# A change to a kernel

A Trainium2 kernel in raw Bass. Each change is traced through the code before it is run; then its result is given, and at the end why.

## The inputs

From the reference program:

~~~python
kernel_name = 'mk_seq_postln_d1_jaxref_r2_810fc7'
_drawn_inputs = setup_inputs
def setup_inputs(seed: int=0):
    np.random.seed(seed)
    _w = jnp.asarray
    def _L0_attn_setup():
        import jax, jax.numpy as jnp
        import numpy as np
        NUM_HEADS = 16
        key = jax.random.key(seed)
        kx, kq, kk, kv = jax.random.split(key, 4)
        N, S, D = (2, 2048, 512)
        scale = 1.0 / np.sqrt(D)
        x = jax.random.normal(kx, (N, S, D), dtype=jnp.float32)
        Wq = jax.random.normal(kq, (D, D), dtype=jnp.float32) * scale
        Wk = jax.random.normal(kk, (D, D), dtype=jnp.float32) * scale
        Wv = jax.random.normal(kv, (D, D), dtype=jnp.float32) * scale
        return {'x': x, 'Wq': Wq, 'Wk': Wk, 'Wv': Wv}
    _L0_attn_in = _L0_attn_setup()
    def _L0_ffn_setup():
        import jax, jax.numpy as jnp
        import numpy as np
        MAX_VAL = 100.0
        key = jax.random.key(seed)
        k1, k2, k3 = jax.random.split(key, 3)
        B, S, D_IN, D_OUT = (4, 4096, 512, 512)
        x = jax.random.normal(k1, (B, S, D_IN), dtype=jnp.float32)
        weights = jax.random.normal(k2, (D_OUT, D_IN), dtype=jnp.float32)
        scale = jnp.ones((D_OUT,), dtype=jnp.float32)
        bias = jax.random.normal(k3, (D_OUT,), dtype=jnp.float32)
        return {'x': x, 'weights': weights, 'scale': scale, 'bias': bias}
    _L0_ffn_in = _L0_ffn_setup()
    _d = {'L0_attn_x': _L0_attn_in['x'], 'L0_attn_Wq': _L0_attn_in['Wq'], 'L0_attn_Wk': _L0_attn_in['Wk'], 'L0_attn_Wv': _L0_attn_in['Wv'], 'L0_ffn_weights': _L0_ffn_in['weights'], 'L0_ffn_scale': _L0_ffn_in['scale'], 'L0_ffn_bias': _L0_ffn_in['bias']}
    _x0 = _d['L0_attn_x']
    _d['L0_attn_x'] = jax.random.normal(jax.random.fold_in(jax.random.key(seed), 1), (4, 2048, 512), dtype=_x0.dtype)
    del _x0
    return _d
def setup_inputs(seed=0):
    import zlib
    import numpy as np
    out = dict(_drawn_inputs(seed))
    spreads = {'L0_ffn_scale': (1.0, 0.2)}
    factors = {}
    for name, (base, spread) in spreads.items():
        noise = np.random.default_rng([zlib.crc32(name.encode()), seed]).standard_normal(out[name].shape)
        drawn = base * np.exp(spread * noise) if base else spread * noise
        out[name] = jnp.asarray(drawn.astype(out[name].dtype))
    for name, factor in factors.items():
        out[name] = (out[name] * factor).astype(out[name].dtype)
    return out
~~~

## The kernel

This version passes the check below. Parts that the changes do not touch are left out, as marked.

~~~python
# ... lines 1 to 5 stand in the diff
BF16 = mybir.dt.bfloat16
FP16 = mybir.dt.float16
INT32 = mybir.dt.int32
ALU = mybir.AluOpType
ACT = mybir.ActivationFunctionType
AX = mybir.AxisListType
P = 128
N, S, D = 4, 2048, 512
H, HD = 16, 32
G = P // HD
NG = H // G
DC = D // P
BLK = 512
TPB = BLK // P
NBLK = N * S // BLK
QB = S // BLK
KT = S // P
ITEMS = N * NG
SCALE = float(HD) ** -0.5
EPS = 1e-5
MAX_VAL = 100.0
# ... lines 27 to 38 left out
P_RING = 8
SLOTS = 3
LAG = 2
DEN_TILES = (8, 10, 12, 13)
DEN_EDGES = (0, 128, 256, 384, BLK)
OUT_AFTER = 2
DEN_AFTER = 13
def project(nc, ctx, dram, args, banks, ffn, early):
    xT, WT, WfT, scale, bias = args
    wf_hi, wf_lo, bias_ones, bias_rows, wf_scaled = ffn
    rows16, v_keys, v_out = early.rows16, early.v_keys, early.v_out
    def sb(name, shape, dt):
        return ctx.enter_context(nc.sbuf_tensor(name, shape, dt))
    def sem(name):
        return ctx.enter_context(nc.semaphore(name))
    w_in = rows16[:].bitcast(FP32).rearrange("p s h t -> p (s h t)").rearrange("p (m c d) -> p m c d", m=4, c=DC)
    q_rows, k_rows = rows16[0:KROWS, 0], rows16[0:KROWS, 1]
    ident = sb("ident", [P, P], FP32)
# ... lines 57 to 59 left out
    x_in = sb("x_in", [P, DC, BLK], FP32)
# ... lines 61 to 66 left out
    norms = sb("norms", [P, 2, NBLK], FP32)
# ... lines 68 to 110 left out
    NQK = 2 * NG
# ... lines 112 to 117 left out
    block = ctx.enter_context(nc.Block())
    @block.sync
    def _(sp):
        for c in range(DC):
            sp.dma_start(x_in[:, c, :], xT[0, :, c, :]).then_inc(s_first[c], 16)
        for c in range(DC):
            sp.dma_start(w_in[:, 1, c, :], WT[1, :, c, :]).then_inc(s_wk[c], 16)
        sp.dma_start(w_in[:, 2], WT[2]).then_inc(s_wv, 16)
        sp.wait_ge(s_xlo, DC)
        sp.dma_start(x_in[:], xT[1]).then_inc(s_x, 16)
        sp.dma_start(w_in[:, 3], WfT).then_inc(s_wf, 16)
        sp.dma_start(scale_b, scale.partition_broadcast(P)).then_inc(s_ffn, 16)
        for row in (0, HD):
            sp.dma_start(bias_in[row:row + 1, :], bias.partition_broadcast(1)).then_inc(s_ffn, 16)
        for b in range(NBLK):
            n, column = b // QB, b % QB * BLK
            if 0 < b < LASTB:
                sp.wait_ge(s_xlo, (b + 1) * DC)
                sp.dma_start(x_in[:], xT[b + 1]).then_inc(s_x, 16)
            if b == LASTB:
                sp.wait_ge(s_qst, 48 * b)
                sp.wait_ge(s_kst, 48 * b)
                sp.wait_ge(s_vst, 16 * b)
                sp.wait_ge(s_scaled, 1)
                sp.wait_ge(s_bias, 3)
                sp.wait_ge(s_wlo, 3 * DC)
                early.load_q(sp, 0, 0)
                early.load_k(sp, 0, 0)
                for c in range(QB):
                    early.load_v(sp, 0, 0, c)
            for first, name, store in ((0, "q", s_qst), (NG, "k", s_kst)):
                for part, src, made in (("_hi", qk_hi, s_lo), ("_lo", qk_lo, s_lo), ("_raw", qk_raw, s_raw)):
                    sp.wait_ge(made, b * NQK + first + NG)
                    sp.sem_inc(s_order, 1)
                    dst = dram[name + part][n, :, column:column + BLK].rearrange("(g p) t -> p g t", p=P)
                    sp.dma_start(dst, src[:, first:first + NG, :]).then_inc(store, 16)
            sp.wait_ge(s_hi, b * NP + NP)
            sp.dma_start(dram["v"][b].rearrange("(t p) d -> p t d", p=P), v_out[:]).then_inc(s_vst, 16)
        sp.wait_ge(s_qst, 48 * NBLK)
        sp.wait_ge(s_kst, 48 * NBLK)
    @block.gpsimd
    def _(pool):
        nc.gpsimd.memset(ident[:], 0.0).then_inc(s_const, 1)
        nc.gpsimd.memset(head_sum[:], 0.0).then_inc(s_const, 1)
        nc.gpsimd.memset(ones_row[:], 1.0).then_inc(s_const, 1)
        pool.wait_ge(s_const, 3)
        nc.gpsimd.affine_select(out=ident[:], in_=ident[:], compare_op=ALU.not_equal, fill=1.0, base=0,
                                pattern=[[-1, P]], channel_multiplier=1).then_inc(s_const, 1)
        for h in range(G):
            if h > 0:
                pool.wait_ge(s_hsum, h)
            cols = head_sum[HD * h:HD * h + HD, :].rearrange("p (r h) -> p h r", h=G)[:, h, :]
            nc.gpsimd.memset(cols, 1.0).then_inc(s_hsum, 1)
        pool.wait_ge(s_hsum, G)
        nc.gpsimd.memset(bias_ones[:].bitcast(FP32), 1.0).then_inc(s_bones, 1)
        pool.wait_ge(s_bones, 1)
        nc.gpsimd.memset(bias_rows[:].bitcast(FP32), 0.0).then_inc(s_bones, 1)
        pool.wait_ge(s_bones, 2)
        pool.wait_ge(s_wlo, 3 * DC)
        pool.wait_ge(s_scaled, 1)
        nc.gpsimd.memset(k_rows[3 * HD:KROWS], K_SHIFT).then_inc(early.s_krow, 1)
# ... lines 179 to 222 left out
        for pair in (range(NG, NG + 2), range(NG + 2, NQK)):
# ... lines 224 to 293 left out
    def _(dve):
# ... lines 295 to 342 left out
        nc.vector.tensor_scalar(bound_sq[:], banks[:, 7, 0:1], BOUND_SLACK, BOUND_SQ_MAX, ALU.mult, ALU.min).then_inc(s_limit, 1)
        nc.vector.tensor_scalar(exceeds[:, 0:1], banks[0:1, 7, 0:1], BOUND_SLACK, BOUND_SQ_MAX, ALU.mult, ALU.is_gt).then_inc(s_top, 1)
# ... lines 345 to 347 left out
        dve.wait_ge(s_bound, 1)
        nc.vector.tensor_scalar(shift[:], bound[:], -SHIFT / K_SHIFT, None, ALU.mult).then_inc(s_top, 1)
        dve.wait_ge(s_top, 7)
        dve.wait_ge(early.s_krow, 1)
# ... lines 352 to 358 stand in the diff
    def sb(name, shape, dt):
        return ctx.enter_context(nc.sbuf_tensor(name, shape, dt))
    def sem(name):
        return ctx.enter_context(nc.semaphore(name))
    q_rows, k_rows = rows16[0:KROWS, 0], rows16[0:KROWS, 1]
# ... lines 364 to 370 stand in the diff
    q_head = probs[0:HD, 0].rearrange("p h t -> p (h t)")
# ... lines 372 to 393 stand in the diff
    m_T = sem("m_T")
    m_neg = sem("m_neg")
    m_store = sem("m_store")
    m_ones = sem("m_ones")
    m_q = sem("m_q")
    m_k = [sem(f"m_k{c}") for c in range(2)]
    UNITS = 2 * KT
    ITEM_UNITS = QB * UNITS
    LAST = ITEMS - 1
# ... lines 403 to 405 left out
    def scores_of(phase, unit):
        slot = (phase * ITEM_UNITS + unit) % SLOTS
# ... lines 408 to 412 left out
    block = ctx.enter_context(nc.Block())
    @block.sync
    def _(sp):
        def store(it, qb):
            cols = slice(qb * BLK, (qb + 1) * BLK)
            sp.wait_ge(a_out, it * QB + qb + 1)
            dst = dram["attn"].rearrange("n (g p) t -> (n g) p t", p=P)[bass.ds(it, 1), :, cols]
            sp.dma_start(dst.rearrange("o p t -> (o p) t"), out_sb[:, qb % 2, :]).then_inc(a_store[qb % 2], 16)
# ... lines 421 to 433 stand in the diff
            with sp.Fori(0, N * H) as h:
                sp.wait_ge(m_neg, h + 1)
                for dst, part in ((q_head, "q_raw"), (k_head, "k_raw")):
                    rows = dram[part].rearrange("n (h r) t -> (n h) r t", r=HD)[bass.ds(h, 1)]
                    sp.dma_start(dst, rows.rearrange("o r t -> (o r) t")).then_inc(m_load, 16)
                sp.wait_ge(m_neg, h + 2)
                row = dram["shift"][bass.ds(h, 1)].rearrange("o (t p) -> (o t) p", p=P)
                sp.dma_start(row, max_neg[:]).then_inc(m_store, 16)
            sp.wait_ge(m_store, 16 * N * H + 16)
            sp.wait_ge(m_ones, 1)
            def exact_block(it, n, g, qb, start):
                st = it * QB + qb
                cols = slice(qb * BLK, (qb + 1) * BLK)
                if not start:
                    sp.wait_ge(a_score, st * UNITS)
                src = dram["q_raw"].rearrange("n (g h r) t -> (n g) r h t", g=NG, r=HD)[bass.ds(it, 1), :, :, cols]
# ... lines 450 to 452 left out
                for c in range(QB):
# ... lines 454 to 457 left out
                    src = dram["k_raw"].rearrange("n (g h r) t -> (n g) r h t", g=NG, r=HD)[bass.ds(it, 1), :, :, chunk]
# ... lines 459 to 463 left out
                    if c == 0 and qb >= 2:
                        store(it, qb - 2)
                    elif c == 0 and not (isinstance(it, int) and it == 0):
                        store(it - 1, qb - 2 + QB)
            exact_block(0, 0, 0, 0, True)
            for qb in range(1, QB):
                exact_block(0, 0, 0, qb, False)
            with sp.Fori(1, ITEMS) as it:
                n = sp.snap(it // NG)
# ... lines 473 to 481 stand in the diff
            for c in range(1, QB):
                load_q(sp, 0, c)
            with sp.Fori(0, LAST) as it:
                ahead = sp.snap(it + 1)
                n_ahead = sp.snap((it + 1) // NG)
                g_ahead = sp.snap((it + 1) % NG)
                for qb in range(QB):
                    st = it * QB + qb
                    if qb == QB - 1:
                        for c in range(QB):
                            sp.wait_ge(a_score, st * UNITS + 2 * TPB * (c + 1))
                            load_k(sp, ahead, c)
                            if c > 0:
                                sp.wait_ge(a_pv, st * KT + TPB * c + P_RING)
                                load_v(sp, n_ahead, g_ahead, c - 1)
                            if c == QB - 1:
                                store(it, qb - 1)
                    sp.wait_ge(a_score, st * UNITS + UNITS)
                    load_q(sp, ahead, qb)
                    if 0 < qb < QB - 1:
                        store(it, qb - 1)
# ... lines 503 to 513 stand in the diff
        nc.gpsimd.memset(ident2[:], 0.0).then_inc(m_id, 1)
        pool.wait_ge(m_id, 1)
# ... lines 516 to 522 stand in the diff
        def merge(it, qb, groups):
            st = it * QB + qb
            for g in groups:
                for pair, heads in enumerate(PAIRS):
                    pool.wait_ge(a_sum[pair], st * KT + EDGES[g + 1] + P_RING)
                    if g > 1:
                        pool.wait_ge(a_merge[qb % 2][pair], merged_after(it, qb, g - 1))
                    pool.sem_inc(a_order, 1)
                    pool.dma_start(total[:, qb % 2, heads], partial[:, g - 1, heads],
                                   accum_op=ALU.add).then_inc(a_merge[qb % 2][pair], 16)
        with pool.Fori(0, LAST) as it:
            for qb in range(QB):
# ... lines 535 to 543 stand in the diff
                pe.wait_ge(a_q[qb], it * FIRST_Q + FIRST_Q)
            if qb == 0 and kt % TPB == 0 and halves[0] == 0:
                pe.wait_ge(a_k[kt // TPB], it * FIRST_K + FIRST_K)
            for half in halves:
                unit = qb * UNITS + 2 * kt + half
                pe.wait_ge(a_prob, it * ITEM_UNITS + unit + 1)
                for i in range(2):
                    h = 2 * half + i
                    for c in range(G):
                        part = slice(HD * c, HD * c + HD)
                        keys = slice(kt * P + HD * c, kt * P + HD * c + HD)
                        last = nc.tensor.matmul(scores_of(phase, unit)[part, i, :], k_rows[:, h, keys],
                                                q_rows[:, h, qb * BLK:(qb + 1) * BLK], start=True, stop=True)
                last.then_inc(a_score, 1)
        def exact_scores(it, phase, qb, kt, halves=(0, 1)):
# ... lines 559 to 605 left out
        def steps(scores, it, phase, qb, tiles):
            for kt in tiles:
# ... lines 608 to 617 left out
                elif kt in DEN_TILES and not (isinstance(it, int) and it == 0):
                    denominators(it - 1, QB - 1, DEN_TILES.index(kt))
        def item(scores, it, phase):
            steps(scores, it, phase, 0, range(HEAD, KT))
            for qb in range(1, QB):
                steps(scores, it, phase, qb, range(KT))
            if it is not LAST:
                steps(scores, it + 1, phase + 1, 0, range(HEAD))
# ... lines 626 to 631 stand in the diff
            steps(scores, 0, 0, 0, range(HEAD))
            if scores is fast_scores:
                for it in range(LAST):
                    item(scores, it, it % SLOTS)
            else:
                with nc.Fori(0, LAST // SLOTS, engines=[pe.engine], hint_back_edge=True) as turn:
# ... lines 638 to 646 left out
        with pe.Else():
            pe.wait_ge(a_const, 1)
            pe.wait_ge(m_id, 2)
            with pe.Fori(0, N * H) as h:
                pe.wait_ge(m_load, h * 32 + 32)
                for t in range(KT):
                    pe.wait_ge(m_max, h * KT + t + 1)
                    if t == 0:
                        pe.wait_ge(m_neg, h + 1)
                    for kb in range(QB):
                        last = nc.tensor.matmul(banks[:, 4 * (t % 2) + kb, :], q_head[:, t * P:(t + 1) * P],
                                                k_head[:, kb * BLK:(kb + 1) * BLK], start=True, stop=True)
                    last.then_inc(m_score, 1)
                pe.wait_ge(m_max, h * KT + KT + 2)
                nc.tensor.transpose(banks[0:KT, 0, 0:P], maxima[:], ident2[:]).then_inc(m_T, 1)
# ... lines 662 to 671 stand in the diff
                for u in range(UNITS):
                    kt, half = divmod(u, 2)
                    act.wait_ge(a_score, st * UNITS + u + 1)
                    before = kt - P_RING if kt >= P_RING else max(v for v in range(KT) if v % P_RING == kt) - KT
                    if half == 0:
                        act.wait_ge(a_pv, st * KT + before + 1 + P_RING)
                    act.wait_ge(a_sum[half], st * KT + before + 1 + P_RING)
                    heads = slice(2 * half, 2 * half + 2)
                    nc.scalar.activation(probs[:, kt % P_RING, heads, :], scores_of(it % SLOTS, qb * UNITS + u), ACT.Exp,
# ... lines 681 to 690 stand in the diff
        with dve.If(needed > 0):
            dve.wait_ge(a_q[0], FIRST_Q)
            dve.wait_ge(a_k[0], FIRST_K)
            nc.vector.memset(k_exact[HD:HD + 1], 1.0).then_inc(m_ones, 1)
            with dve.Fori(0, N * H) as h:
                for t in range(KT):
                    dve.wait_ge(m_score, h * KT + t + 1)
# ... lines 698 to 710 left out
        def item(it, first):
            for qb in range(QB):
                st = it * QB + qb
                for kt in range(KT):
# ... lines 715 to 717 left out
                    for pair, heads in enumerate(PAIRS):
# ... lines 719 to 727 left out
                        else:
                            dve.wait_ge(a_sum[pair], st * KT + kt + P_RING)
                            nc.vector.tensor_tensor(into, into, probs[:, kt % P_RING, heads], ALU.add).then_inc(a_sum[pair], 1)
                    if kt == OUT_AFTER and not (first and qb == 0):
                        copy_out(st - 1, (qb - 1) % 2)
                    if kt == DEN_AFTER and not (first and qb == 0):
                        copy_den(st - 1, (qb - 1) % 2)
        for it in range(ITEMS):
# ... lines 736 to 742 stand in the diff
    def sem(name):
        return ctx.enter_context(nc.semaphore(name))
    PERIOD = 2 * TPB
# ... lines 746 to 773 stand in the diff
    f_attn = sem("f_attn")
    f_res = [sem("f_res1"), sem("f_res2")]
    f_stat = [sem("f_stat1"), sem("f_stat2")]
    f_order = sem("f_order")
    f_std = [sem("f_std1"), sem("f_std2")]
    f_rstd = [sem("f_rstd1"), sem("f_rstd2")]
    f_y = [sem("f_y1"), sem("f_y2")]
    f_yT = sem("f_yT")
    f_yhi = sem("f_yhi")
    f_ylo = sem("f_ylo")
    f_ffn = sem("f_ffn")
# ... lines 785 to 930 stand in the diff
        for which in range(2):
# ... lines 932 to 986 stand in the diff
        self.s_vst = ctx.enter_context(nc.semaphore("s_vst"))
        self.s_krow = ctx.enter_context(nc.semaphore("s_krow"))
        self.s_qrow = ctx.enter_context(nc.semaphore("s_qrow"))
        self.a_q = [ctx.enter_context(nc.semaphore(f"a_q{c}")) for c in range(QB)]
        self.a_k = [ctx.enter_context(nc.semaphore(f"a_k{c}")) for c in range(QB)]
        self.a_v = [ctx.enter_context(nc.semaphore(f"a_v{c}")) for c in range(QB)]
        self.dram = dram
        self.v_src = dram["v"].rearrange("(n b) (t p) (g d) -> n g b p t d", n=N, p=P, g=NG)
    def load_q(self, sp, it, c):
        cols = slice(c * BLK, (c + 1) * BLK)
        for r, part in enumerate(("q_hi", "q_lo", "q_hi")):
            src = self.dram[part].rearrange("n (g h r) t -> (n g) r h t", g=NG, r=HD)[bass.ds(it, 1), :, :, cols]
            sp.dma_start(self.rows16[HD * r:HD * r + HD, 0, :, cols], src.rearrange("o r h t -> (o r) h t")).then_inc(self.a_q[c], 16)
    def load_k(self, sp, it, c):
        cols = slice(c * BLK, (c + 1) * BLK)
        for r, part in enumerate(("k_hi", "k_hi", "k_lo")):
# ... lines 1003 to 1005 left out
        src = self.v_src[bass.ds(n, 1), bass.ds(g, 1), c].rearrange("o u p t d -> p (o u t) d")
        sp.dma_start(self.v_keys[:, c * TPB:(c + 1) * TPB, :], src).then_inc(self.a_v[c], 16)
def build(nc, x, xT, WT, WfT, scale, bias, out):
    def scratch(name, shape, dt):
        return nc.dram_tensor("scratch_" + name, shape, dt, kind="Internal").ap()
    x_blocks = x.rearrange("n (b t p) d -> (n b) p t d", p=P, t=TPB)
    out_tiles = out.rearrange("n (t p) d -> (n t) p d", p=P)
    dram = {k: scratch(k, (N, D, S), FP16) for k in ("q_hi", "q_lo", "k_hi", "k_lo")}
# ... lines 1014 to 1018 left out
    with ExitStack() as whole:
        banks = whole.enter_context(nc.psum_tensor("banks", [P, 8, BLK], FP32))
        ffn = [whole.enter_context(nc.sbuf_tensor(name, shape, FP32R)) for name, shape in (
            ("wf_hi", [P, DC, D]), ("wf_lo", [P, DC, D]), ("bias_ones", [P, P]), ("bias_rows", [P, D]))]
        ffn.append(whole.enter_context(nc.sbuf_tensor("wf_scaled", [P, DC, D], FP32)))
        dram["flag"] = whole.enter_context(nc.sbuf_tensor("flag", [1, 1], INT32))
        dram["uniform"] = whole.enter_context(nc.sbuf_tensor("uniform", [P, 1], FP32))
# ... lines 1026 to 1037 stand in the diff
        return np.asarray(w).reshape(D, DC, P).transpose(2, 1, 0)
    x = np.asarray(inputs["L0_attn_x"])
    arrays = {
        "in_x": x,
        "in_xT": x.reshape(NBLK, BLK, DC, P).transpose(0, 3, 2, 1),
# ... lines 1043 to 1048 left out
def kernel(**inputs):
# ... lines 1050 to 1053 left out
    args = [nc.dram_tensor(name, a.shape, mybir.dt.from_np(a.dtype), kind="ExternalInput").ap() for name, a in arrays.items()]
# ... lines 1055 to 1058 left out
~~~

## The check

Each version is built for the chip and then run in the instruction-level simulator with its race detector on. The run must end, and the outputs must be finite and agree with the reference within bounds. A version can fail by a data race, a semaphore race, a deadlock, NaN or inf, wrong values, a read of memory that it has not written, or a refusal by the build. The simulator fills memory that was never written with NaN and refuses most reads of bytes that still belong to an earlier tile.

## Change 1, to the kernel above

~~~diff
--- before.py
+++ after.py
@@ -1,5 +1,6 @@
 import concourse.bass as bass
 from concourse import mybir
+from collections import namedtuple
 from contextlib import ExitStack
 FP32 = mybir.dt.float32
 FP32R = mybir.dt.float32r
@@ -352,7 +353,7 @@
         for part, cols in enumerate((slice(0, BLK), slice(BLK, S))):
             nc.vector.tensor_scalar(q_rows[3 * HD:KROWS, :, cols], k_rows[3 * HD:KROWS, :, cols], 0.0, shift[3 * HD:KROWS],
                                     ALU.mult, ALU.add).then_inc(early.s_qrow, 1)
-def attend(nc, ctx, dram, banks, ffn, first, early):
+def attend(nc, ctx, dram, banks, ffn, shared, early, last_stage):
     wf_scaled = ffn[4]
     flag = dram["flag"]
     rows16, v_keys = early.rows16, early.v_keys
@@ -364,7 +365,8 @@
     rows32 = rows16[:].bitcast(FP32)
     q_exact = rows32[0:HD + 1, 0, :, 0:BLK]
     k_exact = rows32[0:HD + 1, 1]
-    probs = sb("probs", [P, P_RING, G, BLK], FP32)
+    probs, ident2, m_id, a_pv, a_sum, a_const = (shared.probs, shared.ident, shared.s_ident, shared.a_pv, shared.a_sum,
+                                                 shared.a_const)
     total = sb("total", [P, 2, G, BLK], FP32)
     partial = sb("partial", [P, GROUPS - 1, G, BLK], FP32)
     ones = sb("ones", [P, HD], FP32)
@@ -372,22 +374,17 @@
     k_head = probs[0:HD, 1].rearrange("p h t -> p (h t)")
     maxima = sb("maxima", [P, KT], FP32)
     max_neg = sb("max_neg", [KT, P], FP32)
-    ident2 = sb("ident2", [P, P], FP32)
     out_sb, den_sb = wf_scaled[:, 0:2, :], wf_scaled[:, 2:4, :]
     a_q, a_k, a_v = early.a_q, early.a_k, early.a_v
     load_q, load_k, load_v = early.load_q, early.load_k, early.load_v
-    a_const = sem("a_const")
     a_score = sem("a_score")
     a_prob = sem("a_prob")
-    a_pv = sem("a_pv")
-    a_sum = [sem(f"a_sum{pair}") for pair in range(2)]
     a_order = sem("a_order")
     a_merge = [[sem(f"a_merge{parity}{pair}") for pair in range(2)] for parity in range(2)]
     a_den = sem("a_den")
     a_out = sem("a_out")
     a_dout = sem("a_dout")
     a_store = [sem(f"a_store{h}") for h in range(2)]
-    m_id = sem("m_id")
     m_load = sem("m_load")
     m_score = sem("m_score")
     m_max = sem("m_max")
@@ -421,13 +418,13 @@
             sp.wait_ge(a_dout, it * QB + qb + 1 + 2)
             dst = dram["den"].rearrange("(i h) t -> i h t", h=G)[bass.ds(it, 1), :, cols]
             sp.dma_start(dst.rearrange("o h t -> (o h) t"), den_sb[0:P:HD, qb % 2, :]).then_inc(a_store[qb % 2], 16)
-        def finish_stores():
+        def last_stores():
             for h in range(2):
-                sp.wait_ge(a_store[h], (LAST * QB // 2) * 32 + 32)
-            attn_first, den_first, first_in = first
-            sp.dma_start(attn_first[:], dram["attn"][0, :, 0:BLK].rearrange("(c p) t -> p c t", p=P)).then_inc(first_in, 16)
-            sp.wait_ge(a_const, 5)
-            sp.dma_start(den_first[0:H, :], dram["den"][0:H, 0:BLK]).then_inc(first_in, 16)
+                sp.wait_ge(a_store[h], (LAST * QB // 2) * 32 + 32 + 32)
+            last_stage.load_first(sp)
+            store(LAST, QB - 2)
+            last_stage.load_second(sp)
+            store(LAST, QB - 1)
         sp.wait_ge(early.s_vst, 16 * NBLK)
         needed = sp.value_load(flag[0:1, 0:1])
         with sp.If(needed > 0):
@@ -473,9 +470,7 @@
                 g = sp.snap(it % NG)
                 for qb in range(QB):
                     exact_block(it, n, g, qb, False)
-            store(LAST, QB - 2)
-            store(LAST, QB - 1)
-            finish_stores()
+            last_stores()
         with sp.Else():
             for c in range(1, QB):
                 load_k(sp, 0, c)
@@ -503,11 +498,12 @@
                 sp.wait_ge(a_pv, (it * QB + QB) * KT + P_RING)
                 load_v(sp, n_ahead, g_ahead, QB - 1)
                 store(it, QB - 1)
-            for qb in range(QB):
+            for qb in range(QB - 2):
                 store(LAST, qb)
-            finish_stores()
+            last_stores()
         for h in range(2):
             sp.wait_ge(a_store[h], ITEMS * QB // 2 * 32 + 32)
+        last_stage.load_rest(sp)
     @block.gpsimd
     def _(pool):
         nc.gpsimd.memset(ones[:], 1.0).then_inc(a_const, 1)
@@ -516,7 +512,7 @@
         nc.gpsimd.affine_select(out=ident2[:], in_=ident2[:], compare_op=ALU.not_equal, fill=1.0, base=0,
                                 pattern=[[-1, P]], channel_multiplier=1).then_inc(m_id, 1)
         pool.wait_ge(a_const, 1)
-        nc.gpsimd.memset(first[1][:], 0.0).then_inc(a_const, 4)
+        last_stage.pool_constants(pool)
         pool.sem_inc(m_max, 2)
         pool.sem_inc(m_store, 16)
         pool.sem_inc(m_neg, 1)
@@ -535,9 +531,12 @@
                 merge(it, qb, range(1, GROUPS))
         for qb in range(QB):
             merge(LAST, qb, range(1, GROUPS if qb < QB - 1 else GROUPS - 1))
+        last_stage.wait_for_buffers(pool)
+        last_stage.rest(pool, last_stage.pool_step, 0)
     @block.tensor
     def _(pe):
         pe.sem_inc(a_pv, P_RING)
+        last_stage.pe_credits(pe)
         pe.sem_inc(a_den, 2 * len(DEN_TILES))
         def fast_scores(it, phase, qb, kt, halves=(0, 1)):
             if kt == 0 and halves[0] == 0:
@@ -626,6 +625,7 @@
             else:
                 for piece in range(len(DEN_TILES)):
                     denominators(it, QB - 1, piece)
+                pe.wait_ge(a_dout, ITEMS * QB - 1 + 2)
         def all_items(scores):
             for kt in range(LAG):
                 scores(0, 0, 0, kt)
@@ -662,10 +662,12 @@
             pe.wait_ge(m_neg, N * H + 1)
             pe.wait_ge(m_ones, 1)
             all_items(exact_scores)
+        last_stage.rest(pe, last_stage.pe_step, 0)
     @block.scalar
     def _(act):
         act.sem_inc(a_prob, SLOTS)
         act.sem_inc(a_dout, 2)
+        last_stage.act_credits(act)
         def item(it):
             for qb in range(QB):
                 st = it * QB + qb
@@ -681,10 +683,15 @@
                                          scale=SCALE / GAIN ** 2).then_inc(a_prob, 1)
         for it in range(ITEMS):
             item(it)
+        last_stage.act_table(act)
+        last_stage.wait_for_buffers(act)
+        last_stage.rest(act, last_stage.act_step, 0)
+        last_stage.wait_for_outputs(act)
     @block.vector
     def _(dve):
         for pair in range(2):
             dve.sem_inc(a_sum[pair], P_RING)
+        last_stage.dve_credits(dve)
         dve.sem_inc(a_store[0], 32)
         dve.sem_inc(a_store[1], 32)
         needed = dve.value_load(flag[0:1, 0:1])
@@ -736,7 +743,11 @@
             item(it, it == 0)
         copy_out(ITEMS * QB - 1, 1)
         copy_den(ITEMS * QB - 1, 1)
-def normalise_and_ffn(nc, ctx, dram, x, ffn, first, banks, out):
+        last_stage.wait_for_buffers(dve)
+        last_stage.rest(dve, last_stage.dve_step, 0)
+Stage = namedtuple("Stage", "load_first load_second load_rest pool_constants wait_for_buffers rest pool_step pe_credits pe_step "
+                            "act_credits act_table act_step wait_for_outputs dve_credits dve_step")
+def normalise_and_ffn(nc, ctx, dram, x, ffn, shared, early, banks, out):
     wf_hi, wf_lo, bias_ones, bias_rows, _ = ffn
     def sb(name, shape, dt):
         return ctx.enter_context(nc.sbuf_tensor(name, shape, dt))
@@ -746,28 +757,30 @@
     TILES = N * S // P
     ROUNDS = TILES // PERIOD
     Y_SLOTS = 8
-    ident3 = sb("ident3", [P, P], FP32)
+    LAST_BLOCK = ITEMS * QB - 1
+    FREE_TILES = KT - 2
+    def slot(i):
+        return shared.probs[:, i]
+    rows32 = early.rows16[:].bitcast(FP32).rearrange("p s h t -> p (s h t)").rearrange("p (k d) -> p k d", d=D)
+    ident3 = shared.ident
     eps = sb("eps", [P, 1], FP32)
-    x_in = sb("x_res", [P, 2, TPB, D], FP32)
-    attnT = [first[0], sb("attnT1", [P, DC, BLK], FP32)]
-    den_in = [first[1], sb("den_in1", [P, BLK], FP32)]
+    root = sb("root", [P, 1], FP32)
+    x_in = [early.v_out[:], slot(0)]
+    attnT = [sb("attnT0", [P, DC, BLK], FP32)[:], slot(1)]
+    den_in = [sb(f"den_in{k}", [P, BLK], FP32) for k in range(2)]
     rden = sb("rden", [P, 2, H], FP32)
-    attn = sb("attn", [P, 2, D], FP32)
-    res1 = sb("res1", [P, 2, D], FP32)
-    y = sb("y", [P, Y_SLOTS, D], FP32)
-    yT_hi = sb("yT_hi", [P, 4, D], FP32R)
-    yT_lo = sb("yT_lo", [P, 4, D], FP32R)
-    clipped = sb("clipped", [P, 2, D], FP32)
-    res2 = sb("res2", [P, 2, D], FP32)
-    y2 = sb("y2", [P, 4, D], FP32)
+    attn, res1 = slot(2)[:, 0:2], slot(2)[:, 2:4]
+    clipped, res2 = slot(3)[:, 0:2], slot(3)[:, 2:4]
+    y2 = slot(4)
+    yT_hi, yT_lo = early.yT_hi, early.yT_lo
+    y = rows32[:, Y_SLOTS:2 * Y_SLOTS]
     stats = sb("stats", [P, 2, 2, 6], FP32)
     mean_var = sb("mean_var", [P, 2, 2, 2], FP32)
     std = sb("std", [P, 2, 2, 1], FP32)
     rstd = sb("rstd", [P, 2, 2, 1], FP32)
     offset = sb("offset", [P, 2, 2, 1], FP32)
     f_const = sem("f_const")
-    f_den = sem("f_den")
-    f_in = [first[2], sem("f_in1")]
+    f_in = [sem(f"f_in{k}") for k in range(2)]
     f_x = [sem(f"f_x{k}") for k in range(2)]
     f_aT = sem("f_aT")
     f_rden = sem("f_rden")
@@ -785,146 +798,144 @@
     f_clip = sem("f_clip")
     f_out = [sem(f"f_out{k}") for k in range(4)]
     def aT_bank(s):
-        return banks[:, s % 2, :]
+        return banks[:, 4 + s % 2, :]
     def den_bank(s):
-        return banks[:, 6 + s % 2, 0:H]
+        return banks[:, 6, s % 2 * P:s % 2 * P + H]
     def yT_bank(s):
         return banks[:, 2 + s % 2, :]
     def ffn_bank(s):
-        return banks[:, 4 + s % 2, :]
+        return banks[:, s % 2, :]
     ATTN, LN1, TRANS, FFN, CLIP, LN2 = 0, 1, 2, 4, 5, 6
     def tile(r, j, lag):
         if isinstance(r, int) and not 0 <= r * PERIOD + j - lag < TILES:
             return None, None
         return r * PERIOD + (j - lag), (j - lag) % PERIOD
-    def all_steps(engine, step):
-        for j in range(PERIOD):
+    def rest(engine, step, start):
+        for j in range(start, PERIOD):
             step(0, j)
         with engine.Fori(1, ROUNDS) as r:
             for j in range(PERIOD):
                 step(r, j)
         for j in range(LN2):
             step(ROUNDS, j)
-    block = ctx.enter_context(nc.Block())
-    @block.sync
-    def _(sp):
-        def load_x(b, k):
-            sp.dma_start(x_in[:, k], x[bass.ds(b, 1)].rearrange("o p t d -> p (o t) d")).then_inc(f_x[k], 16)
-        def load(b, batch, column, k):
-            sp.wait_ge(f_res[0], b * TPB + TPB)
-            src = dram["attn"][bass.ds(batch, 1), :, bass.ds(column, BLK)]
-            sp.dma_start(attnT[k][:], src.rearrange("o (c p) t -> p (o c) t", p=P)).then_inc(f_in[k], 16)
-            src = dram["den"].rearrange("(n h) t -> n h t", n=N)[bass.ds(batch, 1), :, bass.ds(column, BLK)]
-            sp.dma_start(den_in[k][0:H, :], src.rearrange("o h t -> (o h) t")).then_inc(f_in[k], 16)
-            load_x(b, k)
-        load_x(0, 0)
-        sp.wait_ge(f_den, 1)
+    def wait_for_buffers(engine):
+        engine.wait_ge(shared.a_pv, LAST_BLOCK * KT + FREE_TILES + P_RING)
+        for pair in range(2):
+            engine.wait_ge(shared.a_sum[pair], LAST_BLOCK * KT + FREE_TILES + P_RING)
+    sp, pool, pe, act, dve = nc.sync, nc.gpsimd, nc.tensor, nc.scalar, nc.vector
+    def load_x(sp, b, k):
+        sp.dma_start(x_in[k], x[bass.ds(b, 1)].rearrange("o p t d -> p (o t) d")).then_inc(f_x[k], 16)
+    def load_rows(sp, b, batch, column, k):
+        src = dram["attn"][bass.ds(batch, 1), :, bass.ds(column, BLK)]
+        sp.dma_start(attnT[k], src.rearrange("o (c p) t -> p (o c) t", p=P)).then_inc(f_in[k], 16)
+        src = dram["den"].rearrange("(n h) t -> n h t", n=N)[bass.ds(batch, 1), :, bass.ds(column, BLK)]
+        sp.dma_start(den_in[k][0:H, :], src.rearrange("o h t -> (o h) t")).then_inc(f_in[k], 16)
+        load_x(sp, b, k)
+    def load_first(sp):
+        sp.wait_ge(f_const, 3)
+        load_rows(sp, 0, 0, 0, 0)
+    def load_second(sp):
+        wait_for_buffers(sp)
+        load_rows(sp, 1, 0, BLK, 1)
+    def load_rest(sp):
         with sp.Fori(0, ROUNDS - 1) as r:
-            blocks = [sp.snap(r * 2 + 1 + i) for i in range(2)]
-            batches = [sp.snap((r * 2 + 1 + i) // QB) for i in range(2)]
-            columns = [sp.snap((r * 2 + 1 + i) % QB * BLK) for i in range(2)]
+            blocks = [sp.snap(r * 2 + 2 + i) for i in range(2)]
+            batches = [sp.snap((r * 2 + 2 + i) // QB) for i in range(2)]
+            columns = [sp.snap((r * 2 + 2 + i) % QB * BLK) for i in range(2)]
             for i in range(2):
-                load(blocks[i], batches[i], columns[i], (1 + i) % 2)
-        load(NBLK - 1, N - 1, (QB - 1) * BLK, 1)
-    @block.gpsimd
-    def _(pool):
-        nc.gpsimd.memset(ident3[:], 0.0).then_inc(f_const, 1)
+                sp.wait_ge(f_res[0], blocks[i] * TPB + TPB)
+                load_rows(sp, blocks[i], batches[i], columns[i], i)
+    def pool_constants(pool):
         nc.gpsimd.memset(eps[:], EPS).then_inc(f_const, 1)
-        nc.gpsimd.memset(den_in[1][:], 0.0).then_inc(f_den, 1)
+        for k in range(2):
+            nc.gpsimd.memset(den_in[k][:], 0.0).then_inc(f_const, 1)
         pool.sem_inc(f_res[0], 2 * TPB)
         pool.sem_inc(f_res[1], Y_SLOTS)
-        pool.wait_ge(f_const, 2)
-        nc.gpsimd.affine_select(out=ident3[:], in_=ident3[:], compare_op=ALU.not_equal, fill=1.0, base=0,
-                                pattern=[[-1, P]], channel_multiplier=1).then_inc(f_const, 1)
-        def step(r, j):
-            t, s = tile(r, j, CLIP)
-            if t is not None:
-                pool.wait_ge(f_clip, t + 1 + 2)
-                pool.wait_ge(f_y[1], t + 1)
-                nc.gpsimd.tensor_tensor(res2[:, s % 2], clipped[:, s % 2], y[:, s % Y_SLOTS], ALU.add).then_inc(f_res[1], 1)
-            t, s = tile(r, j, ATTN)
-            if t is not None:
-                if s % TPB == 0:
-                    pool.wait_ge(f_x[s // TPB], r * 16 + 16)
-                pool.wait_ge(f_attn, t + 1 + 2)
-                pool.wait_ge(f_y[0], t + 1)
-                nc.gpsimd.tensor_tensor(res1[:, s % 2], attn[:, s % 2], x_in[:, s // TPB, s % TPB], ALU.add).then_inc(f_res[0], 1)
-        all_steps(pool, step)
-    @block.tensor
-    def _(pe):
+    def pool_step(r, j):
+        t, s = tile(r, j, CLIP)
+        if t is not None:
+            pool.wait_ge(f_clip, t + 1 + 2)
+            pool.wait_ge(f_y[1], t + 1)
+            nc.gpsimd.tensor_tensor(res2[:, s % 2], clipped[:, s % 2], y[:, s % Y_SLOTS], ALU.add).then_inc(f_res[1], 1)
+        t, s = tile(r, j, ATTN)
+        if t is not None:
+            if s % TPB == 0:
+                pool.wait_ge(f_x[s // TPB], r * 16 + 16)
+            pool.wait_ge(f_attn, t + 1 + 2)
+            pool.wait_ge(f_y[0], t + 1)
+            nc.gpsimd.tensor_tensor(res1[:, s % 2], attn[:, s % 2], x_in[s // TPB][:, s % TPB], ALU.add).then_inc(f_res[0], 1)
+    def pe_credits(pe):
         pe.sem_inc(f_ffn, 4)
-        pe.wait_ge(f_const, 3)
-        def step(r, j):
-            t, s = tile(r, j, ATTN)
-            if t is not None:
-                k = s // TPB
-                cols = slice(s % TPB * P, (s % TPB + 1) * P)
-                if s % TPB == 0:
-                    pe.wait_ge(f_in[k], r * 32 + 32)
-                pe.wait_ge(f_attn, t + 1)
-                for c in range(DC):
-                    nc.tensor.transpose(aT_bank(s)[:, c * P:(c + 1) * P], attnT[k][:, c, cols], ident3[:])
-                nc.tensor.transpose(banks[:, 6 + s % 2, 0:P], den_in[k][:, cols], ident3[:]).then_inc(f_aT, 1)
-            t, s = tile(r, j, TRANS)
-            if t is not None:
-                pe.wait_ge(f_y[0], t + 1 + 2)
-                pe.wait_ge(f_ylo, t + 1)
-                for c in range(DC):
-                    last = nc.tensor.transpose(yT_bank(s)[:, c * P:(c + 1) * P], y[:, s % Y_SLOTS, c * P:(c + 1) * P], ident3[:])
-                last.then_inc(f_yT, 1)
-            t, s = tile(r, j, FFN)
-            if t is not None:
-                pe.wait_ge(f_ylo, t + 1 + 2)
-                pe.wait_ge(f_clip, t + 1)
-                nc.tensor.matmul(ffn_bank(s), bias_ones[:], bias_rows[:], start=True, stop=False)
-                for c in range(DC):
-                    cols = slice(c * P, (c + 1) * P)
-                    for part, w in ((yT_hi, wf_hi), (yT_lo, wf_hi), (yT_hi, wf_lo)):
-                        last = nc.tensor.matmul(ffn_bank(s), part[:, s % 4, cols], w[:, c, :], start=False,
-                                                stop=(c == DC - 1 and w is wf_lo))
-                last.then_inc(f_ffn, 1)
-        all_steps(pe, step)
-    @block.scalar
-    def _(act):
+    def pe_step(r, j):
+        t, s = tile(r, j, ATTN)
+        if t is not None:
+            k = s // TPB
+            cols = slice(s % TPB * P, (s % TPB + 1) * P)
+            if s % TPB == 0:
+                pe.wait_ge(f_in[k], r * 32 + 32)
+            pe.wait_ge(f_attn, t + 1)
+            for c in range(DC):
+                nc.tensor.transpose(aT_bank(s)[:, c * P:(c + 1) * P], attnT[k][:, c, cols], ident3[:])
+            nc.tensor.transpose(banks[:, 6, s % 2 * P:s % 2 * P + P], den_in[k][:, cols], ident3[:]).then_inc(f_aT, 1)
+        t, s = tile(r, j, TRANS)
+        if t is not None:
+            pe.wait_ge(f_y[0], t + 1 + 2)
+            pe.wait_ge(f_ylo, t + 1)
+            for c in range(DC):
+                last = nc.tensor.transpose(yT_bank(s)[:, c * P:(c + 1) * P], y[:, s % Y_SLOTS, c * P:(c + 1) * P], ident3[:])
+            last.then_inc(f_yT, 1)
+        t, s = tile(r, j, FFN)
+        if t is not None:
+            pe.wait_ge(f_ylo, t + 1 + 2)
+            pe.wait_ge(f_clip, t + 1)
+            nc.tensor.matmul(ffn_bank(s), bias_ones[:], bias_rows[:], start=True, stop=False)
+            for c in range(DC):
+                cols = slice(c * P, (c + 1) * P)
+                for part, w in ((yT_hi, wf_hi), (yT_lo, wf_hi), (yT_hi, wf_lo)):
+                    last = nc.tensor.matmul(ffn_bank(s), part[:, s % 4, cols], w[:, c, :], start=False,
+                                            stop=(c == DC - 1 and w is wf_lo))
+            last.then_inc(f_ffn, 1)
+    def act_credits(act):
         act.sem_inc(f_y[0], 2)
         act.sem_inc(f_y[1], 2)
-        def deviation(t, s, which):
-            act.wait_ge(f_stat[which], (t + 1) * 2)
-            act.wait_ge(f_rstd[which], (t + 1) * 2)
-            nc.scalar.activation(std[:, s % 2, which], mean_var[:, s % 2, which, 1:2], ACT.Sqrt, bias=eps[:]).then_inc(f_std[which], 1)
-        def layernorm(t, s, which, src, dst, slots):
-            act.wait_ge(f_rstd[which], (t + 1) * 2 + 4)
-            nc.scalar.activation(dst[:, s % slots], src[:, s % 2], ACT.Identity, scale=rstd[:, s % 2, which],
-                                 bias=offset[:, s % 2, which]).then_inc(f_y[which], 1)
-        act.wait_ge(f_const, 2)
-        def step(r, j):
-            t, s = tile(r, j, LN1)
-            if t is not None:
-                deviation(t, s, 0)
-            t, s = tile(r, j, LN2)
-            if t is not None:
-                deviation(t, s, 1)
-            t, s = tile(r, j, TRANS)
-            if t is not None:
-                act.wait_ge(f_yT, t + 1)
-                act.wait_ge(f_ffn, t + 1)
-                nc.scalar.activation(yT_hi[:, s % 4], yT_bank(s), ACT.Copy).then_inc(f_yhi, 1)
-            t, s = tile(r, j, LN1)
-            if t is not None:
-                act.wait_ge(f_res[1], t + 1)
-                layernorm(t, s, 0, res1, y, Y_SLOTS)
-            t, s = tile(r, j, LN2)
-            if t is not None:
-                act.wait_ge(f_out[s % 4], (r * (PERIOD // 4) + (j - LN2) // 4) * 16 + 16)
-                layernorm(t, s, 1, res2, y2, 4)
-                row = t if isinstance(t, int) else act.snap(t)
-                act.wait_ge(f_y[1], t + 1 + 2)
-                act.dma_start(out[bass.ds(row, 1)].rearrange("o p d -> (o p) d"), y2[:, s % 4]).then_inc(f_out[s % 4], 16)
-        all_steps(act, step)
+    def act_table(act):
+        act.wait_ge(f_const, 1)
+        nc.scalar.activation(root[:], eps[:], ACT.Sqrt)
+    def deviation(t, s, which):
+        act.wait_ge(f_stat[which], (t + 1) * 2)
+        act.wait_ge(f_rstd[which], (t + 1) * 2)
+        nc.scalar.activation(std[:, s % 2, which], mean_var[:, s % 2, which, 1:2], ACT.Sqrt, bias=eps[:]).then_inc(f_std[which], 1)
+    def layernorm(t, s, which, src, dst, slots):
+        act.wait_ge(f_rstd[which], (t + 1) * 2 + 4)
+        nc.scalar.activation(dst[:, s % slots], src[:, s % 2], ACT.Identity, scale=rstd[:, s % 2, which],
+                             bias=offset[:, s % 2, which]).then_inc(f_y[which], 1)
+    def act_step(r, j):
+        t, s = tile(r, j, LN1)
+        if t is not None:
+            deviation(t, s, 0)
+        t, s = tile(r, j, LN2)
+        if t is not None:
+            deviation(t, s, 1)
+        t, s = tile(r, j, TRANS)
+        if t is not None:
+            act.wait_ge(f_yT, t + 1)
+            act.wait_ge(f_ffn, t + 1)
+            nc.scalar.activation(yT_hi[:, s % 4], yT_bank(s), ACT.Copy).then_inc(f_yhi, 1)
+        t, s = tile(r, j, LN1)
+        if t is not None:
+            act.wait_ge(f_res[1], t + 1)
+            layernorm(t, s, 0, res1, y, Y_SLOTS)
+        t, s = tile(r, j, LN2)
+        if t is not None:
+            act.wait_ge(f_out[s % 4], (r * (PERIOD // 4) + (j - LN2) // 4) * 16 + 16)
+            layernorm(t, s, 1, res2, y2, 4)
+            row = t if isinstance(t, int) else act.snap(t)
+            act.wait_ge(f_y[1], t + 1 + 2)
+            act.dma_start(out[bass.ds(row, 1)].rearrange("o p d -> (o p) d"), y2[:, s % 4]).then_inc(f_out[s % 4], 16)
+    def wait_for_outputs(act):
         for k in range(4):
             act.wait_ge(f_out[k], TILES // 4 * 16 + 16)
-    @block.vector
-    def _(dve):
+    def dve_credits(dve):
         dve.sem_inc(f_attn, 2)
         dve.sem_inc(f_ylo, 2)
         dve.sem_inc(f_clip, 2)
@@ -932,55 +943,67 @@
             dve.sem_inc(f_rstd[which], 4)
         for k in range(4):
             dve.sem_inc(f_out[k], 16)
-        def statistics(t, s, which, src, credit):
-            dve.wait_ge(f_res[which], t + 1 + credit)
-            nc.vector.bn_stats(stats[:, s % 2, which], src[:, s % 2]).then_inc(f_stat[which], 1)
-        def aggregate(t, s, which):
-            dve.wait_ge(f_stat[which], t * 2 + 1)
-            dve.sem_inc(f_order, 1)
-            nc.vector.bn_aggr(mean_var[:, s % 2, which], stats[:, s % 2, which]).then_inc(f_stat[which], 1)
-        def reciprocal_std(t, s, which):
-            dve.wait_ge(f_std[which], t + 1)
-            dve.wait_ge(f_y[which], t + 1)
-            nc.vector.reciprocal(rstd[:, s % 2, which], std[:, s % 2, which]).then_inc(f_rstd[which], 1)
-        def offset_of(t, s, which):
-            dve.wait_ge(f_rstd[which], t * 2 + 1 + 4)
-            nc.vector.tensor_scalar(offset[:, s % 2, which], mean_var[:, s % 2, which, 0:1], -1.0, rstd[:, s % 2, which],
-                                    ALU.mult, ALU.mult).then_inc(f_rstd[which], 1)
-        def step(r, j):
-            norms = [(*tile(r, j, lag), which) for lag, which in ((LN1, 0), (LN2, 1))]
-            norms = [(t, s, which) for t, s, which in norms if t is not None]
-            t, s = tile(r, j, CLIP)
-            if t is not None:
-                dve.wait_ge(f_ffn, t + 1 + 4)
-                dve.wait_ge(f_res[1], t + 1 - 2 + Y_SLOTS)
-                nc.vector.tensor_scalar(clipped[:, s % 2], ffn_bank(s), -MAX_VAL, MAX_VAL, ALU.max, ALU.min).then_inc(f_clip, 1)
-            for t, s, which in norms:
-                statistics(t, s, which, (res1, res2)[which], (2 * TPB, Y_SLOTS)[which])
-            attn_t, attn_s = tile(r, j, ATTN)
-            if attn_t is not None:
-                dve.wait_ge(f_aT, attn_t + 1)
-                dve.wait_ge(f_attn, attn_t + 1)
-                nc.vector.reciprocal(rden[:, attn_s % 2], den_bank(attn_s)).then_inc(f_rden, 1)
-            for t, s, which in norms:
-                aggregate(t, s, which)
-            if attn_t is not None:
-                dve.wait_ge(f_rden, attn_t + 1)
-                dve.wait_ge(f_res[0], attn_t + 1 - 2 + 2 * TPB)
-                nc.vector.tensor_tensor(attn[:, attn_s % 2].rearrange("p (h d) -> p h d", h=H),
-                                        aT_bank(attn_s).rearrange("p (h d) -> p h d", h=H),
-                                        rden[:, attn_s % 2].unsqueeze(2).to_broadcast([P, H, HD]), ALU.mult).then_inc(f_attn, 1)
-            for t, s, which in norms:
-                reciprocal_std(t, s, which)
-            for t, s, which in norms:
-                offset_of(t, s, which)
-            t, s = tile(r, j, TRANS)
-            if t is not None:
-                dve.wait_ge(f_yhi, t + 1)
-                nc.vector.tensor_tensor(yT_lo[:, s % 4], yT_bank(s), yT_hi[:, s % 4].bitcast(FP32), ALU.subtract).then_inc(f_ylo, 1)
-        all_steps(dve, step)
+    def statistics(t, s, which, src, credit):
+        dve.wait_ge(f_res[which], t + 1 + credit)
+        nc.vector.bn_stats(stats[:, s % 2, which], src[:, s % 2]).then_inc(f_stat[which], 1)
+    def aggregate(t, s, which):
+        dve.wait_ge(f_stat[which], t * 2 + 1)
+        dve.sem_inc(f_order, 1)
+        nc.vector.bn_aggr(mean_var[:, s % 2, which], stats[:, s % 2, which]).then_inc(f_stat[which], 1)
+    def reciprocal_std(t, s, which):
+        dve.wait_ge(f_std[which], t + 1)
+        dve.wait_ge(f_y[which], t + 1)
+        nc.vector.reciprocal(rstd[:, s % 2, which], std[:, s % 2, which]).then_inc(f_rstd[which], 1)
+    def offset_of(t, s, which):
+        dve.wait_ge(f_rstd[which], t * 2 + 1 + 4)
+        nc.vector.tensor_scalar(offset[:, s % 2, which], mean_var[:, s % 2, which, 0:1], -1.0, rstd[:, s % 2, which],
+                                ALU.mult, ALU.mult).then_inc(f_rstd[which], 1)
+    def dve_step(r, j):
+        norms = [(*tile(r, j, lag), which) for lag, which in ((LN1, 0), (LN2, 1))]
+        norms = [(t, s, which) for t, s, which in norms if t is not None]
+        t, s = tile(r, j, CLIP)
+        if t is not None:
+            dve.wait_ge(f_ffn, t + 1 + 4)
+            dve.wait_ge(f_res[1], t + 1 - 2 + Y_SLOTS)
+            nc.vector.tensor_scalar(clipped[:, s % 2], ffn_bank(s), -MAX_VAL, MAX_VAL, ALU.max, ALU.min).then_inc(f_clip, 1)
+        for t, s, which in norms:
+            statistics(t, s, which, (res1, res2)[which], (2 * TPB, Y_SLOTS)[which])
+        attn_t, attn_s = tile(r, j, ATTN)
+        if attn_t is not None:
+            dve.wait_ge(f_aT, attn_t + 1)
+            dve.wait_ge(f_attn, attn_t + 1)
+            nc.vector.reciprocal(rden[:, attn_s % 2], den_bank(attn_s)).then_inc(f_rden, 1)
+        for t, s, which in norms:
+            aggregate(t, s, which)
+        if attn_t is not None:
+            dve.wait_ge(f_rden, attn_t + 1)
+            dve.wait_ge(f_res[0], attn_t + 1 - 2 + 2 * TPB)
+            nc.vector.tensor_tensor(attn[:, attn_s % 2].rearrange("p (h d) -> p h d", h=H),
+                                    aT_bank(attn_s).rearrange("p (h d) -> p h d", h=H),
+                                    rden[:, attn_s % 2].unsqueeze(2).to_broadcast([P, H, HD]), ALU.mult).then_inc(f_attn, 1)
+        for t, s, which in norms:
+            reciprocal_std(t, s, which)
+        for t, s, which in norms:
+            offset_of(t, s, which)
+        t, s = tile(r, j, TRANS)
+        if t is not None:
+            dve.wait_ge(f_yhi, t + 1)
+            nc.vector.tensor_tensor(yT_lo[:, s % 4], yT_bank(s), yT_hi[:, s % 4].bitcast(FP32), ALU.subtract).then_inc(f_ylo, 1)
+    return Stage(load_first, load_second, load_rest, pool_constants, wait_for_buffers, rest, pool_step, pe_credits, pe_step,
+                 act_credits, act_table, act_step, wait_for_outputs, dve_credits, dve_step)
+class Shared:
+    def __init__(self, nc, ctx):
+        self.probs = ctx.enter_context(nc.sbuf_tensor("probs", [P, P_RING, G, BLK], FP32))
+        self.ident = ctx.enter_context(nc.sbuf_tensor("ident2", [P, P], FP32))
+        self.s_ident = ctx.enter_context(nc.semaphore("m_id"))
+        self.a_pv = ctx.enter_context(nc.semaphore("a_pv"))
+        self.a_sum = [ctx.enter_context(nc.semaphore(f"a_sum{pair}")) for pair in range(2)]
+        self.a_const = ctx.enter_context(nc.semaphore("a_const"))
 class Early:
     def __init__(self, nc, ctx, dram):
+        with ExitStack() as over_rows16:
+            self.yT_hi = over_rows16.enter_context(nc.sbuf_tensor("yT_hi", [P, 4, D], FP32R))
+            self.yT_lo = over_rows16.enter_context(nc.sbuf_tensor("yT_lo", [P, 4, D], FP32R))
         self.rows16 = ctx.enter_context(nc.sbuf_tensor("score_rows", [P, 2, G, S], FP16))
         self.v_keys = ctx.enter_context(nc.sbuf_tensor("v_keys", [P, KT, P], FP32))
         self.v_out = ctx.enter_context(nc.sbuf_tensor("v_out", [P, TPB, D], FP32))
@@ -1026,12 +1049,9 @@
         early = Early(nc, whole, dram)
         with ExitStack() as ctx:
             project(nc, ctx, dram, (xT, WT, WfT, scale, bias), banks, ffn, early)
-        first = (whole.enter_context(nc.sbuf_tensor("attnT0", [P, DC, BLK], FP32)),
-                 whole.enter_context(nc.sbuf_tensor("den_in0", [P, BLK], FP32)), whole.enter_context(nc.semaphore("f_in0")))
-        with ExitStack() as ctx:
-            attend(nc, ctx, dram, banks, ffn, first, early)
-        with ExitStack() as ctx:
-            normalise_and_ffn(nc, ctx, dram, x_blocks, ffn, first, banks, out_tiles)
+        shared = Shared(nc, whole)
+        last_stage = normalise_and_ffn(nc, whole, dram, x_blocks, ffn, shared, early, banks, out_tiles)
+        attend(nc, whole, dram, banks, ffn, shared, early, last_stage)
 def layout(inputs):
     import numpy as np
     def chunks_of_columns(w):
~~~

### Trace

1. Hunks in order.
- `namedtuple` import.
- `attend` takes `shared` and `last_stage`; `probs`, `ident2`, `m_id`, `a_pv`, `a_sum`, `a_const` move to `Shared`.
- `last_stores` replaces `finish_stores`. The pool calls `pool_constants` instead of the `a_const` +4 memset.
- Each engine appends `last_stage.rest` in the same Block. PE gains a wait on `a_dout`.
- The last stage's tiles become views: `x_in` on `v_out` and slot 0, `attnT[1]` on slot 1, `attn`/`res1` on slot 2, `clipped`/`res2` on slot 3, `y2` on slot 4, `y` on the upper half of `rows16`, and `yT_hi`/`yT_lo` under its lower half.
- PSUM: aT moves from banks 0,1 to 4,5; ffn from 4,5 to 0,1; den from `6 + s % 2` to bank 6 alone, columns `s % 2 * P`.
- Loads are split into first, second and rest. In `build`, `attend` and the last stage now share one context.

2. Are slots 0 to 4 free? `LAST_BLOCK` is 16*4-1 = 63 and `FREE_TILES` is 14. The wait is `a_pv >= 63*16 + 14 + 8`, so tiles 0..13 of block 63 are consumed. Tile 13 sits in slot 13 % 8 = 5, and tiles 14 and 15 sit in slots 6 and 7. Both `a_sum` pairs are waited for likewise. Pool, ACT, DVE and SP (`load_second`) all make this wait before touching the slots. Closed by `wait_for_buffers`.

3. Are `q_rows` and `k_rows` dead by then? Scores run `LAG = 2` ahead: the prelude issues tiles 0 and 1. If the step for kt issues score kt+2 before pv kt (that body is left out), score 15 precedes pv 13 on PE. The Trainium skill states on its TensorE page that MATMULs start and complete in program order, so `a_pv` at tile 13 covers the last score read. Sizes: `rows16` has 2*4*2048*2 = 32 KiB; `yT_hi` and `yT_lo` take 8+8 KiB, the q half; `y` is rows 8..15 of 2 KiB, the k half. They do not overlap one another.

4. Does `load_first` overwrite a live `v_out`? SP has passed `sp.wait_ge(early.s_vst, 16 * NBLK)`, so the v stores have read it. `attnT0` is a tile of its own. `den_in` is zeroed before `f_const` reaches 3, which `load_first` waits for. Rows 16..127 are therefore written before PE transposes them.

5. Store counts. Each store adds 32, parity credit 32. Before LAST there are 30 stores per parity: 960+32; `+ 32` more means qb 0 and 1 of LAST. On the fast path `range(QB - 2)` issues exactly those. On the exact path `store(it, qb - 2)` at qb 2 and 3 issues them. Then qb 2 and qb 3 follow the loads. Tile 13 of block 63 needs neither later store, so no cycle appears. The final wait, 32*32+32, comes before `load_rest`.

6. `load_rest`: r = 0 gives blocks 2 and 3, r = 3 gives 8 and 9, r = 6 gives 14 and 15. Block 2 waits for `f_res[0] >= 12`; with credit 8 that is four tiles, block 0 consumed. Block 15 waits for 64, so 56 tiles, through block 13. PE's transposes of those tiles precede through `f_aT` and `f_attn`. Sound.

7. Who orders PE's reads of `ident3` now that `pe.wait_ge(f_const, 3)` is gone? PE waits for `f_in[0] >= 32`; SP issued those DMAs after `f_const >= 3`; the pool's three memsets follow the `affine_select` in its queue. Each Q7 core finishes its shares in order, and completion needs all eight, so the later memset's completion includes the select. ACT's `f_const >= 1` covers `eps`, the first of them.

8. PSUM at the hand-over. LAST has phase 15 % 3 = 0; units 125, 126 and 127 use slots 2, 0 and 1. If each pv waits for its exps, as its operands require, banks 0..5 are idle after pv 15. Block 63's output and denominator appear to use bank 7 by parity, the mapping itself being in left-out lines. `pe.wait_ge(a_dout, ITEMS * QB - 1 + 2)` is 65: credits 2 plus 63 copies, through block 62, which frees bank 6. The new stage never writes bank 7, so DVE's last copies are undisturbed.

9. Are accesses inside bank 6 ordered? PE writes `banks[:, 6, s % 2 * P:s % 2 * P + P]`; DVE reads `banks[:, 6, s % 2 * P:s % 2 * P + H]` in the reciprocal. The columns for s = 0 and 1 are 0..127 and 128..255, one 512-column bank, all partitions.
PE, tile 0: `f_attn >= 1`, met by credit 2; den transpose, `f_aT` = 1. At j = 1, TRANS and FFN give None, and tile 1 waits for `f_attn >= 2`, still met by credit. PE writes bank 5, then bank 6 columns 128..255.
DVE, tile 0: waits for `f_aT >= 1` and reads bank 6 columns 0..15. Nothing makes PE's tile 1 write wait for that read.

10. Does steady state close it? For tile t+1 PE waits for `f_attn >= t+2`, meaning t completed: tiles 0..t-1. The reciprocal of tile t comes after. At step t PE also waits through `f_y[0]` for y of t-2 and `f_ylo` for t-4; at most these reach DVE's step t-1. At t = 20, PE may write tile 21's columns while DVE reads tile 20's. The same holds at t = 62, for tiles 62 and 63. The credit of two was right with banks 6 and 7 alternating; with one bank it lets writer and reader of adjacent tiles share it.

11. What does that mean? The PSUM page of the Trainium skill says that a TensorE write and a VectorE read on one bank and quadrant collide even at disjoint columns, and that guarding must go by bank and quadrant, not by address. The bytes are disjoint, so a check by address alone would be silent. The four aT transposes between the two den writes make overlap in time less frequent, but are not an order.

12. Remaining places. Visible SBUF growth is `den_in[1]`, 2 KiB, plus small columns; the total needs left-out constants. `root` has no reader. f_out credits come from DVE before the DMAs, and ACT's first wait needs them.

13. Weighing: buffer reuse, store counts and the bank 7 hand-over close. The open access is bank 6, PE writing tile t+1 against DVE reading tile t, unordered from the first pair onward. The forecast is a PSUM bank conflict, reported as a race. The doubt is whether the detector judges by bank or by bytes; by bytes, the version would pass.

Verdict before the run: it fails with a data race (chance of passing: 45 in 100).

### Result

The version failed with a data race.

~~~text
PsumBankConflict: PSUM bank conflict (core 0): DVE READ(banks) and the earlier PE WRITE(banks) both use PSUM bank 6, partitions 0-31, and nothing orders them: the earlier instruction is PE instruction #28075 and engine DVE is only synchronized with PE instructions through #28070.
Prior Instruction I-40541 :  PE Matmult out=[dt.float32@banks_set+3200:[[4096, 128], [1, 128]]] in=[dt.float32@ident2_set:[[128, 128], [1, 128]], dt.float32@den_in0_set+128:[[512, 128], [1, 128]]] start_tensor_calc=True stop_tensor_calc=True is_transpose=True tile_size=(128, 128) tile_position=(0, 0)  update:S[f_aT]++1
Current Instruction I-53685 : DVE Reciprocal wait:S[f_attn]>=1 out=[dt.float32@rden_set:[[32, 128], [1, 16]]] in=[dt.float32@banks_set+3072:[[4096, 128], [1, 16]]]  update:S[f_rden]++1
~~~

## Trying a fix

Steps 9 to 11 found it. PE #28075 is tile 1's denominator transpose, at `banks` offset 3200 (3072 + 128); DVE's `Reciprocal` reads tile 0 at 3072. DVE is synchronized only through #28070. Each denominator write needs the previous tile's `f_rden` before it.

~~~diff
--- before.py
+++ after.py
@@ -877,4 +877,6 @@
             for c in range(DC):
                 nc.tensor.transpose(aT_bank(s)[:, c * P:(c + 1) * P], attnT[k][:, c, cols], ident3[:])
+            if not (isinstance(t, int) and t == 0):
+                pe.wait_ge(f_rden, t)
             nc.tensor.transpose(banks[:, 6, s % 2 * P:s % 2 * P + P], den_in[k][:, cols], ident3[:]).then_inc(f_aT, 1)
         t, s = tile(r, j, TRANS)
~~~

`f_rden >= t` means that tiles 0 to t-1 have been read, so bank 6 alternates strictly between PE and DVE. The next `f_rden` increment follows this write through `f_aT`, so it is ordered after the wait. DVE reaches that earlier reciprocal using only earlier PE steps, so no cycle appears. Banks 0 to 5 keep their parity guards. The risk is a second fault in the new hand-over or the left-out lines. Chance of passing: 86 in 100.

The patched version passed the check.

The run confirms that the `f_rden` wait removes the reported conflict and hides no second fault from this check; the patched version was not run on a chip. The patch cures the fault, since every denominator write after tile 0's now follows the previous tile's reciprocal. It gives up the overlap that the credit of two allowed between that write and that read. The `f_attn` guards of banks 4 and 5 stay unchanged.

## Why change 1 failed

The deciding rule is in the message and in the Trainium skill's PSUM page: two engines on one bank and quadrant collide even at disjoint columns. A chip can be harmed when the accesses overlap in time (not run).

The original kernel used `6 + s % 2`. There, tile t+2 reuses tile t's bank only at `f_attn` >= t+3. That includes tile t's product, which follows its reciprocal through `f_rden`.

The trace in hindsight. Step 9 decided it, naming exactly the reported pair. Step 10's credits recount correctly: `f_attn >= t+2` less 2 leaves t products. Step 11 gave the right rule, and the result settles step 13's doubt whether the detector "judges by bank or by bytes": by bank.

One false step, 1: "Each engine appends `last_stage.rest`"; SP appends `last_stage.load_rest(sp)` instead, and only the other four run `rest`.

Steps 3 and 8 rested on left-out lines: the step order in PE, the score banks, and the parity of the output banks. Step 8's 65 = 2 + 63 copies is right, and the patched version keeps that wait and passes.

To carry over. When a change packs alternating PSUM buffers into different columns of one bank, recheck the semaphore credit by bank and quadrant. A credit of two that was sound for two banks lets TensorE write the bank while VectorE still reads the previous tile there.
